# A change to a kernel

A Trainium2 kernel in raw Bass. Each change is traced through the code before it is run; then its result is given, and at the end why.

## The inputs

From the reference program:

~~~python
kernel_name = 'mk_sandwich_d1_jaxref_r8_d1d55c'
~~~

The reference program's inputs, by name, type and shape:

~~~text
L0_attn_x: float32 [4, 1024, 128]
L0_attn_W_dq: float32 [128, 32]
L0_attn_W_uq: float32 [32, 128]
L0_attn_W_dkv: float32 [128, 32]
L0_attn_W_uk: float32 [32, 128]
L0_attn_W_uv: float32 [32, 128]
L0_attn_W_o: float32 [128, 128]
L0_ffn_wqkv: float32 [2, 128, 1536]
L0_ffn_q_scale: float32 [2, 64]
L0_ffn_k_scale: float32 [2, 64]
L0_ffn_wo: float32 [2, 512, 128]
L0_ffn_ln_g: float32 [2, 128]
L0_ffn_ln_b: float32 [2, 128]
L0_ffn_w1: float32 [2, 128, 682]
L0_ffn_b1: float32 [2, 682]
L0_ffn_w2: float32 [2, 341, 128]
L0_ffn_b2: float32 [2, 128]
~~~

## The kernel

This version passes the check below. Parts that the changes do not touch are left out, as marked.

~~~python
from contextlib import ExitStack
import numpy as np
import concourse.bass as bass
from concourse import mybir
F32 = mybir.dt.float32
BF16 = mybir.dt.bfloat16
ALU = mybir.AluOpType
ACT = mybir.ActivationFunctionType
AX = mybir.AxisListType
B, S, D = 4, 1024, 128
P = 128
NT = B * S // P
TB = S // P
NCH = NT // 4
NH, DK, DC = 16, 8, 32
# ... lines 16 to 21 stand in the diff
VA = DK + 1
VPAD = 32 - VA
SCALE0 = float(1.0 / np.sqrt(np.float32(DK)))
NEG = -1e30
EPS = 1e-5
DEPTH, HEADS, DH, WIN = 2, 8, 64, 64
INNER = HEADS * DH
QK_SCALE = 8.0
KEYS = 3 * WIN
HID = int(D * 4 * 2 / 3)
HC = 114
HCS = [HC, HC, HID - 2 * HC]
def ge(eng, sem, count):
    if isinstance(count, int) and count <= 0:
        return
# ... lines 37 to 39 left out
def load_group(sp, io, sb, b, g):
    into = sb["stack_in"][g]
    q_src = io["q_parts"][b, g].rearrange("a d j n -> (a d) (j n)").unsqueeze(1).broadcast_to((3 * DK, 3, HG * S))
    k_src = io["k_parts"][b, g].rearrange("d r j n -> (d r) (j n)").unsqueeze(0).broadcast_to((3, 3 * DK, HG * S))
    sp.dma_start(sb["qs"][0:ROWS, g, :, :], q_src).then_inc(into, 16)
    sp.dma_start(sb["ks"][0:ROWS, g, :, :], k_src).then_inc(into, 16)
def project(nc, io, sb):
    with ExitStack() as ctx:
        def tile(name, shape, dt=F32):
            return ctx.enter_context(nc.sbuf_tensor(name, shape, dt))
        def sem(name):
            return ctx.enter_context(nc.semaphore(name))
# ... lines 52 to 60 left out
        rem = tile("p_rem", [P, 2, 2, 512])
        parts = sb["parts"]
        psT = ctx.enter_context(nc.psum_tensor("p_psT", [P, 2, 512], F32))
        psC = ctx.enter_context(nc.psum_tensor("p_psC", [P, 512], F32))
        psQK = ctx.enter_context(nc.psum_tensor("p_psQK", [P, 2, 512], F32))
# ... lines 66 to 68 left out
        stats_done, mean_done, var_done, rstd_done = sem("stats_done"), sem("mean_done"), sem("var_done"), sem("rstd_done")
        xn_done, xnT_done, xnT_copied = sem("xn_done"), sem("xnT_done"), sem("xnT_copied")
        down_turned, down_copied, w_done = sem("down_turned"), sem("down_copied"), sem("w_done")
        qk_done, v_done, v_copied = sem("qk_done"), sem("v_done"), sem("v_copied")
        hi_done, rem1_done, mid_done, parts_done = sem("hi_done"), sem("rem1_done"), sem("mid_done"), sem("parts_done")
        parts_out = sb["parts_out"]
        ones_set, w_copied = sem("ones_set"), sem("w_copied")
        block = ctx.enter_context(nc.Block())
        x_v = io["x"].rearrange("b (t p) c -> p (b t) c", p=P)
        @block.sync
        def _(sp):
            sp.dma_start(sb["x"][:, 0:4, :], x_v[:, 0:4, :]).then_inc(x_in[0], 16)
            sp.dma_start(sb["x"][:, 4:8, :], x_v[:, 4:8, :]).then_inc(x_in[1], 16)
            sp.wait_ge(w_in, 16 * 6)
            sp.dma_start(sb["x"][:, 8:NT, :], x_v[:, 8:NT, :]).then_inc(x_in[2], 16)
# ... lines 84 to 108 stand in the diff
                     (sb["w_uq"][0:DC, :], io["W_uq"]), (sb["w_ukv"][DC:2 * DC, 0:D], io["W_uk"]),
                     (sb["w_ukv"][DC:2 * DC, D:2 * D], io["W_uv"])]
            for dst, src in loads:
                act.dma_start(dst, src).then_inc(w_in, 16)
            def copy_xnT(c, par):
                at_least(act, xnT_done, 0, c, 1)
                at_least(act, v_done, 0, c, -1)
                act.activation(xnT[:, par, :], psT[:, par, :], ACT.Copy).then_inc(xnT_copied, 1)
            def normal(c, par):
                at_least(act, shift_done, 0, c, 1)
                at_least(act, xnT_done, 0, c, -1)
                for t in range(4):
# ... lines 121 to 126 stand in the diff
                    act.wait_ge(ones_set, 3)
                for g in range(NG):
                    src = psV[:, :].rearrange("p (t g j d) -> p g t j d", t=4, g=NG, j=HG)[:, g]
                    dst = sb["v_all"][:, g, bass.ts(c, 4), :].rearrange("p t (j a) -> p t j a", a=VA)[:, :, :, 0:DK]
                    i = act.activation(dst, src, ACT.Copy)
# ... lines 132 to 138 stand in the diff
            pool.memset(sb["eps"], EPS).then_inc(ones_set, 1)
            def powers(c, par):
                pool.wait_ge(mean_done, c + 1)
                at_least(pool, xn_done, 0, c, -1)
                pool.tensor_tensor(ve[:, par, :], mv[:, par, :, 1], sb["eps"][:, 0:4], ALU.add).then_inc(var_done, 1)
                pool.wait_ge(var_done, c + 1)
                pool.tensor_tensor(rstd[:, par, :], ve[:, par, :], sb["mhalf"][:, 0:4], ALU.pow).then_inc(rstd_done, 1)
            pool.wait_ge(ones_set, 3)
            pipelined(pool, NCH, 2, [(0, powers)])
        @block.vector
        def _(dve):
            dve.memset(sb["v_flat"], 1.0).then_inc(ones_set, 1)
            def mean(c, par):
                if isinstance(c, int) and c < 3:
                    dve.wait_ge(x_in[c], 16)
                for t in range(4):
                    i = dve.bn_stats(stats[:, par, t, :], sb["x"][:, c * 4 + t, :])
                i.then_inc(stats_done, 1)
                dve.wait_ge(stats_done, c + 1)
                at_least(dve, shift_done, 0, c, -1)
                at_least(dve, rstd_done, 0, c, -1)
                carry_wait(dve, sb)
                for t in range(4):
                    i = dve.bn_aggr(mv[:, par, t, :], stats[:, par, t, :])
                i.then_inc(mean_done, 1)
            def shifts(c, par):
                dve.wait_ge(rstd_done, c + 1)
                at_least(dve, xn_done, 0, c, -1)
# ... lines 167 to 182 stand in the diff
                    dve.tensor_copy(w_heads[:, w, :].rearrange("p (g d j) -> p g d j", g=NG, j=HG),
                                    psQK[:, w, 0:D].rearrange("p (g j d) -> p g d j", g=NG, j=HG)).then_inc(w_copied, 1)
                dve.tensor_copy(w_heads[:, 2, :], psQK[:, 1, D:2 * D]).then_inc(w_copied, 1)
            def cut_q(c, par):
                if isinstance(c, int) and c == 0:
                    copy_weights()
                cut(c, par, 0)
            def cut_k(c, par):
                cut(c, par, 1)
            pipelined(dve, NCH, 2, [(3, cut_q), (1, shifts), (0, mean), (3, cut_k)])
        @block.tensor
        def _(pe):
            pe.wait_ge(w_in, 16 * 6)
            pe.transpose(psC[0:2 * DC, 0:P], sb["w_down"], sb["ident"]).then_inc(down_turned, 1)
            pe.wait_ge(down_copied, 1)
            pe.matmul(psQK[:, 0, 0:D], w_downT[0:DC, :], sb["w_uq"][0:DC, :], start=True, stop=True)
            pe.matmul(psQK[:, 1, 0:2 * D], w_downT[DC:2 * DC, :], sb["w_ukv"][DC:2 * DC, :], start=True, stop=True).then_inc(w_done, 1)
# ... lines 200 to 205 left out
            def heads(c, par):
                if isinstance(c, int) and c == 0:
                    pe.wait_ge(w_copied, 3)
                at_least(pe, xnT_copied, 0, c, 1)
                for w in range(2):
                    if not isinstance(c, int) or c > 0:
                        pe.wait_ge(rem1_done, 2 * c + w - 1)
                    pe.matmul(psQK[:, w, :], w_heads[:, w, :], xnT[:, par, :], start=True, stop=True).then_inc(qk_done, 1)
                if not isinstance(c, int) or c > 0:
# ... lines 215 to 218 left out
            pipelined(pe, NCH, 2, [(2, transposes), (3, heads)])
# ... lines 220 to 244 left out
    before = sum(1 for s2 in range(NSTAGE) for h2 in range(2) if nm_turn_group(s2, h2) < G)
# ... lines 246 to 254 left out
def attend(nc, io, sb):
    with ExitStack() as ctx:
        def tile(name, shape, dt=F32):
            return ctx.enter_context(nc.sbuf_tensor(name, shape, dt))
        def sem(name):
            return ctx.enter_context(nc.semaphore(name))
# ... lines 261 to 272 left out
        psEb = psE[:, :, :].bitcast(BF16)
        stack_in, nm_in = sb["stack_in"], [sem("nm_in_a"), sem("nm_in_b")]
        m_ready, m_read = sem("m_ready"), sem("m_read")
        e_ready, e_read = sem("e_ready"), sem("e_read")
        masked, av_done, o_copied, rec_done = sem("masked"), sem("av_done"), sem("o_copied"), sem("rec_done")
        nm_merged, nm_step, nm_parts = sem("nm_merged"), sem("nm_step"), sem("nm_parts")
        block = ctx.enter_context(nc.Block())
        GROUPS = range(NSTAGE * NGR)
        @block.sync
        def _(sp):
            def send_maxima(s, half):
                sp.wait_ge(e_read, nm_slot(s, half) + 1)
                cols = slice(512 * half, 512 * half + 512)
                sp.dma_start(qs[ROWS:KROWS, s % NG, :, cols], nmT[:, s % 2, cols].unsqueeze(1).broadcast_to((NM, HG, 512))).then_inc(nm_in[half], 16)
            send_maxima(0, 0)
# ... lines 288 to 295 stand in the diff
                if e > 0 and e + NG - 1 < NSTAGE:
                    sp.wait_ge(av_done, e * NGR)
                    load_group(sp, io, sb, (e + NG - 1) // NG, (e + NG - 1) % NG)
                if e + 1 < NSTAGE:
                    send_maxima(e + 1, 1)
            for half in range(2):
                sp.wait_ge(nm_in[half], 16 * NSTAGE)
        @block.tensor
        def _(pe):
            def max_unit(u):
                s, (i, j, kc) = u // NMU, MAX_UNITS[u % NMU]
                g, r = s % NG, max_slot(u)
                if u % NMU == 0:
                    pe.wait_ge(stack_in[g], 32 * (s // NG + 1))
                n = min(512, (i + 1) * P - 512 * kc)
# ... lines 311 to 381 left out
        def _(act):
            def exps(G):
# ... lines 384 to 386 left out
                for j in range(HG):
                    r = exp_slot(G, j)
                    act.wait_ge(e_ready, r + 1)
                    act.activation(prob[G % NPROB][:, j, 0:w], psE[:, r % NRING, 0:w], ACT.Exp, scale=SCALE0).then_inc(e_read, 1)
            def copy_maxima(s, half):
# ... lines 392 to 394 left out
                act.activation(nmT[:, s % 2, 512 * half:512 * half + 512], psEb[0:NM, r % NRING, 0:512], ACT.Copy).then_inc(e_read, 1)
            def copy_outputs(e, qc):
# ... lines 397 to 399 left out
                act.activation(oT[:, qc, :], psO[:, qc, :], ACT.Copy).then_inc(o_copied, 1)
# ... lines 401 to 414 left out
        def _(pool):
# ... lines 416 to 419 left out
            def cut_maxima(s, half):
# ... lines 421 to 432 left out
                pool.tensor_tensor(nmr[:, half, :], whole, part[0], ALU.subtract).then_inc(nm_step, 1)
# ... lines 434 to 436 left out
                pool.tensor_tensor(part[2], nmr[:, half, :], part[1], ALU.subtract).then_inc(nm_parts, 1)
# ... lines 438 to 449 left out
        def _(dve):
            def maximum(u):
# ... lines 452 to 457 left out
                dve.tensor_reduce(nm[:, s % 2, kc, i, j:j + 1], psM[:, r % NRING, 0:n], AX.X, ALU.max, negate=True).then_inc(m_read, 1)
# ... lines 459 to 462 left out
            def outputs(e, qc):
# ... lines 464 to 470 left out
                dve.tensor_tensor(out, ps[:, :, :, 0:DK], rec[:, qc, :, :].unsqueeze(3).broadcast_to((P, 4, HG, DK)), ALU.mult).then_inc(m_read, 1)
# ... lines 472 to 481 left out
def pipelined(eng, n, ring, steps):
    deepest = max(lag for lag, _ in steps)
    def slot(s, place, whole):
        for lag, fn in steps:
            if whole or 0 <= s - lag < n:
                fn(s - lag, (place - lag) % ring)
    for s in range(n + deepest):
        slot(s, s % ring, False)
def at_least(eng, sem, base, t, k):
    if isinstance(t, int) and t + k <= 0:
        return
    eng.wait_ge(sem, base + t + k)
WINDOW_LOADS = 16 * (4 + 4 * DEPTH)
def load_window_weights(sp, io, sb):
    loads = [(sb["cos"], io["c_cos"]), (sb["sin"], io["c_sin"]), (sb["mask_w"], io["c_mask_w"]), (sb["carry"], io["c_carry"])]
    for l in range(DEPTH):
        loads += [(sb["wqkv"][:, l * 3 * INNER:(l + 1) * 3 * INNER], io["wqkv"][l]),
                  (sb["wo"][:, l * 4 * D:(l + 1) * 4 * D].rearrange("p (c n) -> p c n", n=D), io["wo"][l].rearrange("(c p) n -> p c n", p=P))]
        loads += [(sb["scales"][:, l, w, :], io[name][l:l + 1, :].broadcast_to((P, DH))) for w, name in ((0, "q_scale"), (1, "k_scale"))]
    for dst, src in loads:
        sp.dma_start(dst, src).then_inc(sb["w_in"], 16)
def load_mlp_weights(nc, sp, io, sb, layer):
# ... lines 504 to 509 left out
    with nc.allow_non_contiguous_dma("a bias to a partition each"):
        for w in range(2):
            for c in range(3):
                sp.dma_start(b1[0:HCS[c], w, c:c + 1], b1_l[w, c * HC:c * HC + HCS[c]].unsqueeze(1)).then_inc(w_in, 16)
        sp.dma_start(sb["lg"], io["ln_g"][layer].unsqueeze(1)).then_inc(w_in, 16)
        sp.dma_start(sb["lb"], io["ln_b"][layer].unsqueeze(1)).then_inc(w_in, 16)
    sp.dma_start(sb["b2"], io["b2"][bass.ds(layer, 1), :].broadcast_to((P, D))).then_inc(w_in, 16)
    sp.dma_start(sb["shift"], io["c_shift"]).then_inc(w_in, 16)
    sp.dma_start(sb["carry_m"], io["c_carry_m"]).then_inc(w_in, 16)
def mix(nc, io, sb):
    with ExitStack() as ctx:
        def tile(name, shape, dt=F32):
            return ctx.enter_context(nc.sbuf_tensor(name, shape, dt))
        def sem(name):
            return ctx.enter_context(nc.semaphore("m_" + name))
# ... lines 525 to 547 left out
        def _(pe):
# ... lines 549 to 562 left out
            pipelined(pe, NCH, 4, [(1, turn), (1, project_out)])
        @block.scalar
        def _(act):
            def copy(c, r):
                at_least(act, oT_done, 0, c, 1)
                at_least(act, a_done, 0, c, -1)
                act.activation(ocT[:, r % 2, :, :].rearrange("p t c -> p (t c)"), psT[:, r % 2, :], ACT.Copy).then_inc(oT_copied, 1)
            def stage(c, r):
                at_least(act, oT_done, 0, c, -1)
                act.activation(oc[:, r % 2, :, :], sb["o_tok"][:, bass.ts(c, 4), :], ACT.Copy).then_inc(o_staged, 1)
            def normal(w, c, p, outs, ins, done):
                at_least(act, shift_done[w], 0, c, 1)
                for t in range(4):
                    i = act.activation(outs(t), ins(t), ACT.Identity, scale=rstd[:, w, p, t:t + 1], bias=shift[:, w, p, t:t + 1])
                i.then_inc(done, 1)
            def normal_a(c, r):
                at_least(act, x1_done, 0, c, -1)
                normal(0, c, r, lambda t: an[:, r % 2, t, :], lambda t: psA[:, r, t * P:(t + 1) * P], an_done)
            def layers_input(c, r):
                normal(1, c, r, lambda t: sb["xf"][:, c * 4 + t, :], lambda t: sb["x"][:, c * 4 + t, :], xf_done)
            pipelined(act, NCH, 4, [(1, copy), (0, stage), (3, normal_a), (5, layers_input)])
        @block.gpsimd
        def _(pool):
            def powers(w):
                def fn(c, p):
# ... lines 588 to 591 left out
                    pool.tensor_tensor(rstd[:, w, p, :], ve[:, w, p, :], sb["mhalf"][:, 0:4], ALU.pow).then_inc(rstd_done[w], 1)
                return fn
            pipelined(pool, NCH, 4, [(3, powers(1)), (1, powers(0))])
        @block.vector
        def _(dve):
            def shifts(w, c, p):
                at_least(dve, rstd_done[w], 0, c, 1)
                at_least(dve, (an_done, xf_done)[w], 0, c, -3)
                dve.scalar_tensor_tensor(out=shift[:, w, p, :], in0=mv[:, w, p, :, 0], scalar=-1.0, in1=rstd[:, w, p, :],
                                         op0=ALU.mult, op1=ALU.mult).then_inc(shift_done[w], 1)
# ... lines 602 to 619 left out
                at_least(dve, an_done, 0, c, 1)
                x = sb["x"][:, bass.ts(c, 4), :]
                dve.tensor_tensor(x, x, an[:, p, :, :], ALU.add).then_inc(x1_done, 1)
                at_least(dve, x1_done, 0, c, 1)
                moments(1, c, r, lambda t: sb["x"][:, c * 4 + t, :])
            pipelined(dve, NCH, 4, [(1, moments_a), (3, residual), (4, shifts_x), (2, shifts_a)])
def window(nc, io, sb, layer):
    base = layer * NT
    with ExitStack() as ctx:
        def tile(name, shape, dt=F32):
            return ctx.enter_context(nc.sbuf_tensor(f"{name}{layer}", shape, dt))
        def sem(name):
            return sb["kept"]("w_" + name)
        wqkv, wo = sb["wqkv"], sb["wo"]
        cos, sin = tile("w_cos", [P, TB, 2, DH]), tile("w_sin", [P, TB, 2, DH])
# ... lines 635 to 648 stand in the diff
        oT = tile("w_oT", [P, 4, P])
        psQK = ctx.enter_context(nc.psum_tensor(f"w_psQK_{layer}", [P, 2, 512], F32))
        psV = ctx.enter_context(nc.psum_tensor(f"w_psV_{layer}", [P, 512], F32))
        psT = ctx.enter_context(nc.psum_tensor(f"w_psT_{layer}", [P, 2, 512], F32))
        psS = ctx.enter_context(nc.psum_tensor(f"w_psS_{layer}", [P, 2, 512], F32))
        psO = ctx.enter_context(nc.psum_tensor(f"w_psO_{layer}", [P, 512], F32))
        w_in, tables, zeroed = sb["w_in"], sem("tables"), sem("zeroed")
        xc_in = [sem("xc_in0"), sem("xc_in1")]
        vb_in = [sem(f"vb_in{r}") for r in range(4)]
        xT_done, hT_copied, carried = sem("xT_done"), sem("hT_copied"), sem("carried")
# ... lines 659 to 665 stand in the diff
        block = ctx.enter_context(nc.Block())
        def halves(eng, s, t, k):
            if isinstance(t, int) and 2 * t + k <= 0:
                return
            eng.wait_ge(s, base * 2 + t * 2 + k)
        def slots(eng, slot):
            for s in range(NT + 4):
                slot(s, s % 4, False)
        @block.sync
        def _(sp):
            def load_x(t, r):
                at_least(sp, xT_done, base, t, -1)
                sp.dma_start(xc[:, r % 2, :], sb["xf"][:, t, :]).then_inc(xc_in[r % 2], 16)
            def spread_v(t, r):
                at_least(sp, v_copied, base, t, 1)
                halves(sp, av_done, t, -4)
# ... lines 682 to 687 left out
            pipelined(sp, NT, 4, [(0, lambda t, r: None if isinstance(t, int) and t < 2 else load_x(t, r)), (2, spread_v)])
        @block.tensor
        def _(pe):
# ... lines 691 to 696 left out
            def project_qk(t, r, w):
# ... lines 698 to 701 left out
                pe.matmul(psQK[:, w, :], hT[:, r % 2, 0:P], wqkv[:, bass.ds(layer * (3 * INNER) + w * INNER, INNER)], start=True, stop=True).then_inc(qk_done, 1)
            def project_v(t, r):
                at_least(pe, v_copied, base, t, 0)
                pe.matmul(psV[:, :], hT[:, r % 2, 0:P], wqkv[:, bass.ds(layer * (3 * INNER) + 2 * INNER, INNER)], start=True, stop=True).then_inc(v_done, 1)
            def turn_qk(t, r):
                at_least(pe, unit_done, base, t, 1)
                at_least(pe, hT_copied, base, t, 4 if not isinstance(t, int) else min(4, NT - t))
                at_least(pe, pT_copied[1], base, t, -1)
                for w in range(2):
                    for c in range(4):
                        i = pe.transpose(psT[:, w, c * P:(c + 1) * P], rot[:, r % 2, w * INNER + c * P:w * INNER + (c + 1) * P], sb["ident"])
                i.then_inc(qkT_done, 1)
            def scores(t, r):
# ... lines 715 to 718 left out
                halves(pe, exp_done, t, 0)
                for w in range(2):
                    pe.matmul(psS[:, w, :].rearrange("p (c k) -> p c k", c=4), sb["ident_b"],
                              sb["mask_w"][:, t % TB, :].unsqueeze(1).broadcast_to((P, 4, P)), start=True, stop=False, skip_group_check=True)
                for c in range(4):
                    cols = slice(c * P, (c + 1) * P)
                    for w in range(2):
                        rows = slice(DH * w, DH * w + DH)
                        lower = kT[rows, p, c, :].rearrange("p (a k) -> p a k", a=3)[:, 0:3:2, :]
                        pe.matmul(psS[0:WIN, w, cols].rearrange("p (a k) -> p a k", a=2), qT[rows, p, c, 0:WIN], lower,
                                  start=False, stop=True, skip_group_check=True)
                    for w in range(2):
                        rows = slice(DH * w, DH * w + DH)
                        i = pe.matmul(psS[WIN:P, w, cols], qT[rows, p, c, WIN:P], kT[rows, p, c, 0:P], start=False, stop=True, skip_group_check=True)
                i.then_inc(s_done, 2)
            def turn_p(t, r, b):
                p = r % 2
                if b == 0:
                    at_least(pe, prob_done, base, t, 1)
                    for copied in (qT_copied, kT_copied):
                        at_least(pe, copied, base, t, 1 if isinstance(t, int) and t == NT - 1 else 2)
# ... lines 740 to 742 left out
            def values(t, r, b):
                at_least(pe, pT_copied[b], base, t, 1)
                if b == 0:
                    at_least(pe, xf_done, base, t, 0)
                    pe.wait_ge(vb_in[r], (base + t - r) * 8 + 32)
                    if not isinstance(t, int) or t > 0:
                        rb = (r - 1) % 4
                        pe.wait_ge(vb_in[rb], (base + t - 1 - rb) * 8 + 32)
                for u, src in ((0, vb[r]), (1, v[r])):
                    for i4 in range(4):
                        h = 4 * b + i4
                        c, w = h // 2, h % 2
                        i = pe.matmul(psO[DH * w:DH * w + DH, c * P + WIN * u:c * P + WIN * (u + 1)], src[:, h * DH:(h + 1) * DH],
# ... lines 756 to 791 left out
        def _(act):
            def copy_hT(t, r):
# ... lines 794 to 797 left out
                act.activation(hT[0:WIN, p, 0:P], psT[0:WIN, 0, 0:P], ACT.Copy)
                act.activation(hT[WIN:P, p, 1:P + 1], psT[WIN:P, 0, 0:P], ACT.Copy).then_inc(hT_copied, 1)
            def copy_raw(t, r):
                halves(act, qk_done, t, 2)
                for used in (t1_done, t2_done):
                    at_least(act, used, base, t, -1)
                act.activation(raw[:, r % 2, :].rearrange("p (w n) -> p w n", w=2), psQK[:, :, :], ACT.Copy).then_inc(raw_done, 1)
            def squares(t, r):
                at_least(act, raw_done, base, t, 1)
                at_least(act, ss_done, base, t, 0)
                act.activation(sq[:, :], raw[:, r % 2, :], ACT.Square).then_inc(sq_done, 1)
            def copy_v(t, r):
                at_least(act, v_done, base, t, 1)
                halves(act, av_done, t, -6)
                if not isinstance(t, int) or t >= 4:
                    act.wait_ge(vb_in[r], (base + t - r) * 8)
                act.activation(v[r][:, :], psV[:, :], ACT.Copy).then_inc(v_copied, 1)
            def copy_qT(t, r):
                at_least(act, qkT_done, base, t, 1)
                act.activation(qT[:, r % 2, :, :], psT[:, 0, :].rearrange("p (c n) -> p c n", c=4), ACT.Copy).then_inc(qT_copied, 1)
            def exps(t, r, w):
                p = r % 2
                halves(act, bias_done, t, w + 1)
# ... lines 821 to 827 stand in the diff
                halves(act, av_done, t, -1)
                act.activation(pT[:, 0, :, :], psT[:, 0, :].rearrange("p (b n) -> p b n", b=4), ACT.Copy).then_inc(pT_copied[0], 1)
            def copy_oT(t, r):
                halves(act, av_done, t, 2)
                at_least(act, y_done, base, t, 0)
                act.activation(oT[:, :, :], psO[:, :].rearrange("p (c n) -> p c n", c=4), ACT.Copy).then_inc(oT_copied, 1)
            def slot(s, r, whole):
                def runs(t):
                    return whole or 0 <= t < NT
                r2, r3 = (r - 2) % 4, (r - 3) % 4
                if runs(s):
                    copy_raw(s, r)
                if runs(s - 2):
                    copy_qT(s - 2, r2)
                if runs(s):
                    squares(s, r)
                    copy_v(s, r)
# ... lines 845 to 858 left out
        @block.gpsimd
        def _(pool):
            def rotate(t, r):
                at_least(pool, raw_done, base, t, 1)
                at_least(pool, rot_done, base, t, 0)
                out, src = (x.rearrange("p (w h u d) -> p w h u d", w=2, h=HEADS, u=2) for x in (t2[:, :], raw[:, r % 2, :]))
                for half in range(2):
                    for w in range(2):
                        tab = sin[:, t % TB, w, half * 32:half * 32 + 32].unsqueeze(1).broadcast_to((P, HEADS, 32))
                        i = pool.tensor_tensor(out[:, w, :, half, :], src[:, w, :, 1 - half, :], tab, ALU.mult)
                i.then_inc(t2_done, 1)
                at_least(pool, t1_done, base, t, 1)
                at_least(pool, t2_done, base, t, 1)
                at_least(pool, qkT_done, base, t, -1)
# ... lines 873 to 881 stand in the diff
        def _(dve):
            dve.memset(hT[WIN:P, 1, P:P + 1], 0.0).then_inc(zeroed, 1)
            dve.memset(kT[:, 1, :, :], 0.0).then_inc(zeroed, 1)
            dve.memset(vb[0][WIN:P, :], 0.0).then_inc(zeroed, 1)
            dve.wait_ge(w_in, WINDOW_LOADS)
            for w in range(2):
                sc = sb["scales"][:, bass.ds(layer, 1), w, :].broadcast_to((P, TB, DH))
                dve.tensor_tensor(cos[:, :, w, :], sb["cos"][:, :, w, :], sc, ALU.mult).then_inc(tables, 1)
                for half in range(2):
                    sc = sb["scales"][:, bass.ds(layer, 1), w, 32 - 32 * half:64 - 32 * half].broadcast_to((P, TB, 32))
                    part = slice(32 * half, 32 * half + 32)
                    dve.tensor_tensor(sin[:, :, w, part], sb["sin"][:, :, w, part], sc, ALU.mult).then_inc(tables, 1)
            dve.wait_ge(zeroed, layer * 3 + 3)
            dve.wait_ge(tables, layer * 6 + 6)
            def carry(t, r):
# ... lines 897 to 899 left out
                dve.tensor_scalar(hT[WIN:P, p, 0:1], hT[WIN:P, 1 - p, P:P + 1], sb["carry"][WIN:P, bass.ds(t % TB, 1)], None,
                                  ALU.mult).then_inc(carried, 1)
            def sums(t, r):
                at_least(dve, sq_done, base, t, 1)
                dve.tensor_reduce(ss[:, r % 2, :], sq[:, :].rearrange("p (h d) -> p h d", d=DH), AX.X, ALU.add).then_inc(ss_done, 1)
                at_least(dve, ss_done, base, t, 1)
                at_least(dve, rn_done, base, t, -1)
                dve.tensor_scalar(ssm[:, r % 2, :], ss[:, r % 2, :], 1e-24, None, ALU.max).then_inc(ssm_done, 1)
            def cosines(t, r):
                at_least(dve, raw_done, base, t, 1)
                at_least(dve, rot_done, base, t, 0)
                dve.tensor_tensor(t1[:, :].rearrange("p (w h d) -> p w h d", w=2, d=DH), raw[:, r % 2, :].rearrange("p (w h d) -> p w h d", w=2, d=DH),
                                  cos[:, t % TB, :, :].unsqueeze(2).broadcast_to((P, 2, HEADS, DH)), ALU.mult).then_inc(t1_done, 1)
            def normalise(t, r):
# ... lines 914 to 921 stand in the diff
                at_least(dve, prev_copied, base, t, 0)
                dve.tensor_copy(kT[:, p, :, 0:P], psT[:, 1, :].rearrange("p (c n) -> p c n", c=4)).then_inc(kT_copied, 1)
                halves(dve, s_done, t, -2)
                dve.tensor_copy(kT[:, p, :, P:KEYS], kT[:, 1 - p, :, WIN:P]).then_inc(prev_copied, 1)
            def maxima(t, r, w):
# ... lines 927 to 936 stand in the diff
                dve.tensor_copy(pT[:, 1, :, :], psT[:, 1, :].rearrange("p (b n) -> p b n", b=4)).then_inc(pT_copied[1], 1)
            def divide(t, r):
                p = r % 2
                halves(dve, exp_done, t, 2)
                dve.reciprocal(rden[:, p, :], den[:, p, :]).then_inc(rden_done, 1)
                at_least(dve, rden_done, base, t, 1)
                pr = prob[:, p, :, :, :].rearrange("p w c k -> p (w c) k")
                dve.tensor_tensor(pr, pr, rden[:, p, :].unsqueeze(2).broadcast_to((P, HEADS, P)), ALU.mult).then_inc(prob_done, 1)
            def residual(t, r):
                at_least(dve, y_done, base, t, 1)
                dve.tensor_tensor(sb["xf"][:, t, :], sb["xf"][:, t, :], psO[:, 0:P], ALU.add).then_inc(xf_done, 1)
            def slot(s, r, whole):
                def runs(t):
                    return whole or 0 <= t < NT
# ... lines 951 to 974 left out
def mlp(nc, io, sb, layer):
    base = layer * NCH
    with ExitStack() as ctx:
        def tile(name, shape, dt=F32):
            return ctx.enter_context(nc.sbuf_tensor(f"{name}{layer}", shape, dt))
        def sem(name):
            return sb["kept"]("f_" + name)
# ... lines 982 to 986 left out
        last = tile("f_last", [P, NCH + 1, WIN])
# ... lines 988 to 996 left out
        def units(eng, s, c, k, per=3):
            if isinstance(c, int) and per * c + k <= 0:
# ... lines 999 to 1002 left out
        def _(pe):
# ... lines 1004 to 1038 left out
            pipelined(pe, NCH, 2, [(0, shift_half), (3, down), (1, turn), (2, up)])
        @block.gpsimd
        def _(pool):
            def powers(c, r):
# ... lines 1043 to 1046 left out
                pool.tensor_tensor(rstd[:, p, :], ve[:, p, :], sb["mhalf"][:, 0:4], ALU.pow).then_inc(rstd_done, 1)
            pipelined(pool, NCH, 2, [(0, powers)])
        @block.scalar
        def _(act):
            act.wait_ge(w_in, (layer + 1) * LOADS)
            def affine(c, r):
                at_least(act, hnT_done, base, c, 1)
                units(act, u_done, c, -6, 6)
                act.activation(hT[:, r % 2, :], psT[:, :], ACT.Identity, scale=lg[:, 0:1], bias=lb[:, 0:1]).then_inc(hT_done, 1)
            def gelu(c, r):
                for m in range(3):
# ... lines 1058 to 1060 left out
                    act.activation(gate[0:M, m, :], psU[0:M, (2 * m) % 3, :], ACT.Gelu, bias=b1[0:M, 1, m:m + 1]).then_inc(gate_done, 1)
            pipelined(act, NCH, 2, [(1, affine), (2, gelu)])
        @block.vector
        def _(dve):
# ... lines 1065 to 1076 left out
            def norm(c, r):
# ... lines 1078 to 1080 left out
                for t in range(4):
                    dve.tensor_scalar(hn[:, p, t, 0:WIN], sb["xf"][:, c * 4 + t, 0:WIN], mv[:, p, t, 0:1], rstd[:, p, t:t + 1], ALU.subtract, ALU.mult)
                    i = dve.tensor_scalar(hn[:, p, t, WIN:D], psH[:, p, t * WIN:(t + 1) * WIN], mv[:, p, t, 0:1], rstd[:, p, t:t + 1], ALU.subtract, ALU.mult)
                i.then_inc(hn_done, 1)
            def gated(c, r):
                p = r % 2
                for m in range(3):
# ... lines 1088 to 1092 left out
                    dve.scalar_tensor_tensor(out=act_t[0:M, p, m, :], in0=psU[0:M, (2 * m + 1) % 3, :], scalar=b1[0:M, 0, m:m + 1],
                                             in1=gate[0:M, m, :], op0=ALU.add, op1=ALU.mult).then_inc(act_done, 1)
            def residual(c, r):
# ... lines 1096 to 1099 left out
                dve.tensor_tensor(xs, xs, b2[:, :].unsqueeze(1).broadcast_to((P, 4, D)), ALU.add).then_inc(xf_done, 1)
# ... lines 1101 to 1103 left out
            dst = last[:, 0:NCH, :].rearrange("p (b u) n -> p b u n", u=2)[:, :, 1, :]
            dve.tensor_copy(dst, src).then_inc(last_set, 2)
            dve.wait_ge(w_in, (layer + 1) * LOADS)
            pipelined(dve, NCH, 2, [(3, residual), (0, statistics), (2, gated), (0, norm)])
def last_norm(nc, io, sb):
    with ExitStack() as ctx:
        def tile(name, shape, dt=F32):
            return ctx.enter_context(nc.sbuf_tensor(name, shape, dt))
        def sem(name):
            return ctx.enter_context(nc.semaphore("l_" + name))
# ... lines 1114 to 1121 left out
        def _(sp):
            for pair in range(NCH // 2):
                for p in range(2):
                    c = pair * 2 + p
                    sp.wait_ge(y_done, c + 1)
                    sp.dma_start(out_v[:, bass.ts(c, 4), :], y[:, p, :, :]).then_inc(y_out[p], 16)
            for p in range(2):
                sp.wait_ge(y_out[p], 16 * (NCH // 2))
        @block.gpsimd
        def _(pool):
            def powers(c, r):
# ... lines 1133 to 1136 left out
                pool.tensor_tensor(rstd[:, p, :], ve[:, p, :], sb["mhalf"][:, 0:4], ALU.pow).then_inc(rstd_done, 1)
            pipelined(pool, NCH, 2, [(0, powers)])
        @block.vector
        def _(dve):
# ... lines 1141 to 1150 left out
            def finish(c, r):
                p = r % 2
                at_least(dve, rstd_done, 0, c, 1)
                for t in range(4):
                    i = dve.tensor_scalar(yn[:, p, t, :], sb["xf"][:, c * 4 + t, :], mv[:, p, t, 0:1], rstd[:, p, t:t + 1], ALU.subtract, ALU.mult)
                i.then_inc(yn_done, 1)
                at_least(dve, yn_done, 0, c, 1)
                if not isinstance(c, int) or c >= 2:
                    dve.wait_ge(y_out[p], (c - p) * 8)
                dve.tensor_tensor(y[:, p, :, :], yn[:, p, :, :], sb["x"][:, bass.ts(c, 4), :], ALU.add).then_inc(y_done, 1)
            pipelined(dve, NCH, 2, [(0, moments), (1, finish)])
def latent_attention_and_window_layers(nc, io):
    io["q_parts"] = nc.dram_tensor("q_parts", (B, NG, 3, DK, HG, S), BF16).ap()
    io["k_parts"] = nc.dram_tensor("k_parts", (B, NG, DK, 3, HG, S), BF16).ap()
    with ExitStack() as ctx:
        def tile(name, shape, dt=F32):
            return ctx.enter_context(nc.sbuf_tensor(name, shape, dt))
        sb = {
# ... lines 1169 to 1171 left out
            "mhalf": tile("mhalf", [P, 16])[:, :],
            "eps": tile("eps", [P, 16])[:, :],
            "spare": tile("spare", [P, 1])[:, :],
            "carry": tile("carry", [P, TB])[:, :],
            "xf": tile("xf_sb", [P, NT, D])[:, :, :],
            "o_tok": tile("o_tok", [P, NT, D])[:, :, :],
            "w_o": tile("w_o", [P, D])[:, :],
        }
        with ExitStack() as first:
            def early(name, shape, dt=F32):
                return first.enter_context(nc.sbuf_tensor(name, shape, dt))[:]
            sb["mask_q"] = early("mask_q", [P, P], BF16)
            sb["mask_k"] = early("mask_k", [P, P], BF16)
            sb["w_down"] = early("w_down", [P, 2 * DC])
            sb["w_uq"] = early("w_uq", [DC, D])
            sb["w_ukv"] = early("w_ukv", [2 * DC, 2 * D])
            sb["v_flat"] = early("v_all", [P, NG * NT * HG * VA + VPAD])
            sb["v_all"] = sb["v_flat"][:, 0:NG * NT * HG * VA].rearrange("p (g t a) -> p g t a", g=NG, t=NT)
# ... lines 1190 to 1197 stand in the diff
        sb["mask_w"] = tile("mask_w", [P, TB, P], BF16)[:, :, :]
        sb["wqkv"], sb["wo"] = tile("w_wqkv", [P, DEPTH * 3 * INNER])[:, :], tile("w_wo", [P, DEPTH * 4 * D])[:, :]
        sb["scales"] = tile("w_scales", [P, DEPTH, 2, DH])[:, :, :, :]
        sb["cos"], sb["sin"] = tile("cos_given", [P, TB, 2, DH])[:, :, :, :], tile("sin_given", [P, TB, 2, DH])[:, :, :, :]
        sb["w_in"], sb["f_in"] = ctx.enter_context(nc.semaphore("w_w_in")), ctx.enter_context(nc.semaphore("f_w_in"))
        sb["w1"], sb["w2"] = tile("f_w1", [P, 2 * HID])[:, :], tile("f_w2", [HC, 3, D])[:, :, :]
        sb["b1"], sb["b2"] = tile("f_b1", [HC, 2, 3])[:, :, :], tile("f_b2", [P, D])[:, :]
        sb["lg"], sb["lb"] = tile("f_lg", [P, 1])[:, :], tile("f_lb", [P, 1])[:, :]
        sb["shift"], sb["carry_m"] = tile("f_shift", [P, P])[:, :], tile("f_carry", [P, P])[:, :]
        named = {}
        def kept(name):
            if name not in named:
                named[name] = ctx.enter_context(nc.semaphore(name))
            return named[name]
# ... lines 1212 to 1217 left out
def constants():
# ... lines 1219 to 1229 left out
    mask = np.broadcast_to(ok[:, None, :], (P, TB, P)).copy()
    mask[:WIN, 0, WIN:] = False
    c["c_mask_w"] = np.where(mask, 0.0, NEG).astype(bf)
    c["c_carry"] = np.broadcast_to((np.arange(TB) > 0).astype(f), (P, TB)).copy()
# ... lines 1234 to 1236 left out
    half = np.arange(0, DH, 2, dtype=f)
    inv = (f(1.0) / np.power(f(10000.0), half / f(DH))).astype(f)
    t = np.arange(S, dtype=f)
    freqs = (t[:, None] * inv[None, :]).astype(f)
    base = ((half + f(0.4 * DH)) / f(1.4 * DH)).astype(f)
    power = ((t - f(S // 2)) / f(WIN // 2)).astype(f)
    scale = np.power(base[None, :], power[:, None]).astype(f)
    cos, sin = np.cos(freqs).astype(f), np.sin(freqs).astype(f)
    two = lambda a, b: np.concatenate([a, b], axis=-1)
    cosines = np.stack([two(cos * scale, cos * scale) * f(QK_SCALE), two(cos / scale, cos / scale)], 1)
    sines = np.stack([two(-sin * scale, sin * scale) * f(QK_SCALE), two(-sin / scale, sin / scale)], 1)
    for name, x in (("c_cos", cosines), ("c_sin", sines)):
        c[name] = np.ascontiguousarray(x.reshape(TB, P, 2, DH).transpose(1, 0, 2, 3).astype(f))
# ... lines 1250 to 1267 left out
~~~

## The check

Each version is built for the chip and then run in the instruction-level simulator with its race detector on. The run must end, and the outputs must be finite and agree with the reference within bounds. A version can fail by a data race, a semaphore race, a deadlock, NaN or inf, wrong values, a read of memory that it has not written, or a refusal by the build. The simulator fills memory that was never written with NaN and refuses most reads of bytes that still belong to an earlier tile.

## Change 1, to the kernel above

~~~diff
--- before.py
+++ after.py
@@ -16,6 +16,7 @@
 HG = 4
 NG = NH // HG
 NPAIR = 9
+PARTS = 4
 ROWS = NPAIR * DK
 NM = 3 * HG
 KROWS = ROWS + NM
@@ -84,25 +85,24 @@
             sp.dma_start(sb["ks"][ROWS:KROWS, :, :, :], io["c_sel"]).then_inc(sb["const_in"], 16)
             for dst, src in ((sb["ident_b"], io["c_ident_b"]), (sb["mask_q"], io["c_mask_q"]), (sb["mask_k"], io["c_mask_k"])):
                 sp.dma_start(dst, src).then_inc(sb["const_in"], 16)
-            def send(pair, par):
-                c = pair * 2 + par
+            def send(c):
+                pair, par, place = c // 2, c % 2, c % PARTS
                 sp.wait_ge(parts_done, 2 * c + 2)
                 cols = slice(512 * par, 512 * par + 512)
                 for a in range(3):
                     sp.dma_start(io["q_parts"][pair, :, a, :, :, cols].rearrange("g d j n -> g (d j) n"),
-                                 parts[:, par, 0, a, :]).then_inc(parts_out[par], 16)
+                                 parts[:, place, 0, a, :]).then_inc(parts_out[place], 16)
                     sp.dma_start(io["k_parts"][pair, :, :, a, :, cols].rearrange("g d j n -> (g d) j n"),
-                                 parts[:, par, 1, a, :]).then_inc(parts_out[par], 16)
-            send(0, 0)
-            send(0, 1)
-            for par in range(2):
-                sp.wait_ge(parts_out[par], 16 * 6)
+                                 parts[:, place, 1, a, :]).then_inc(parts_out[place], 16)
+            for c in range(PARTS):
+                send(c)
+            for c in range(2):
+                sp.wait_ge(parts_out[c], 16 * 6)
             sp.wait_ge(v_copied, 2)
             load_group(sp, io, sb, 0, 0)
+            for c in range(PARTS, NCH):
+                send(c)
             load_group(sp, io, sb, 0, 1)
-            for pair in range(1, NCH // 2):
-                for par in range(2):
-                    send(pair, par)
         @block.scalar
         def _(act):
             loads = [(sb["ident"], io["c_ident"]), (sb["w_down"][:, 0:DC], io["W_dq"]), (sb["w_down"][:, DC:2 * DC], io["W_dkv"]),
@@ -121,6 +121,15 @@
                     i = act.activation(xn[:, par, t, :], sb["x"][:, c * 4 + t, :], ACT.Identity,
                                        scale=rstd[:, par, t:t + 1], bias=shift[:, par, t:t + 1])
                 i.then_inc(xn_done, 1)
+            def high(c, par):
+                place = c % PARTS
+                if c >= PARTS:
+                    act.wait_ge(parts_out[place], (c // PARTS) * (16 * 6))
+                for w in range(2):
+                    if c == 0:
+                        act.wait_ge(w_copied, 3)
+                    act.wait_ge(qk_done, 2 * c + w + 1)
+                    act.activation(parts[:, place, w, 0, :], psQK[:, w, :], ACT.Copy).then_inc(hi_done, 1)
             def copy_v(c, par):
                 act.wait_ge(v_done, c + 1)
                 if isinstance(c, int) and c == 0:
@@ -132,7 +141,7 @@
                 i.then_inc(v_copied, 1)
             act.wait_ge(down_turned, 1)
             act.activation(w_downT[:, :], psC[0:2 * DC, 0:P], ACT.Copy).then_inc(down_copied, 1)
-            pipelined(act, NCH, 2, [(2, copy_xnT), (1, normal), (3, copy_v)])
+            pipelined(act, NCH, 2, [(2, copy_xnT), (3, high), (1, normal), (3, copy_v)])
         @block.gpsimd
         def _(pool):
             pool.memset(sb["mhalf"], -0.5).then_inc(ones_set, 1)
@@ -167,16 +176,13 @@
                 dve.scalar_tensor_tensor(out=shift[:, par, :], in0=mv[:, par, :, 0], scalar=-1.0, in1=rstd[:, par, :],
                                          op0=ALU.mult, op1=ALU.mult).then_inc(shift_done, 1)
             def cut(c, par, w):
-                if w == 0 and (not isinstance(c, int) or c >= 2):
-                    dve.wait_ge(parts_out[par], (c - par) * (8 * 6))
-                dve.wait_ge(qk_done, 2 * c + w + 1)
-                dve.tensor_copy(parts[:, par, w, 0, :], psQK[:, w, :]).then_inc(hi_done, 1)
+                place = c % PARTS
                 dve.wait_ge(hi_done, 2 * c + w + 1)
-                dve.tensor_tensor(rem[:, par, w, :], psQK[:, w, :], parts[:, par, w, 0, :], ALU.subtract).then_inc(rem1_done, 1)
+                dve.tensor_tensor(rem[:, par, w, :], psQK[:, w, :], parts[:, place, w, 0, :], ALU.subtract).then_inc(rem1_done, 1)
                 dve.wait_ge(rem1_done, 2 * c + w + 1)
-                dve.tensor_copy(parts[:, par, w, 1, :], rem[:, par, w, :]).then_inc(mid_done, 1)
+                dve.tensor_copy(parts[:, place, w, 1, :], rem[:, par, w, :]).then_inc(mid_done, 1)
                 dve.wait_ge(mid_done, 2 * c + w + 1)
-                dve.tensor_tensor(parts[:, par, w, 2, :], rem[:, par, w, :], parts[:, par, w, 1, :], ALU.subtract).then_inc(parts_done, 1)
+                dve.tensor_tensor(parts[:, place, w, 2, :], rem[:, par, w, :], parts[:, place, w, 1, :], ALU.subtract).then_inc(parts_done, 1)
             def copy_weights():
                 dve.wait_ge(w_done, 1)
                 for w in range(2):
@@ -288,8 +294,8 @@
             send_maxima(0, 1)
             for g in range(2, NG):
                 load_group(sp, io, sb, 0, g)
-            for par in range(2):
-                sp.wait_ge(sb["parts_out"][par], 16 * 6 * (NCH // 2))
+            for place in range(PARTS):
+                sp.wait_ge(sb["parts_out"][place], 16 * 6 * (NCH // PARTS))
             for e in range(NSTAGE):
                 if e + 1 < NSTAGE:
                     send_maxima(e + 1, 0)
@@ -635,14 +641,14 @@
         xc = tile("w_xc", [P, 2, D])
         hT = tile("w_hT", [P, 2, P + 1])
         sq = tile("w_sq", [P, 2 * INNER])
-        ss, ssm, rn = tile("w_ss", [P, 2, 16]), tile("w_ssm", [P, 2, 16]), tile("w_rn", [P, 4, 16])
+        ss, ssm, rn = tile("w_ss", [P, 2, 16]), tile("w_ssm", [P, 2, 16]), tile("w_rn", [P, 2, 16])
         raw = tile("w_raw", [P, 2, 2 * INNER])
         t1, t2 = tile("w_t1", [P, 2 * INNER]), tile("w_t2", [P, 2 * INNER])
         rot = tile("w_rot", [P, 2, 2 * INNER])
         qT, kT = tile("w_qT", [P, 2, 4, P]), tile("w_kT", [P, 2, 4, KEYS])
         v = [tile(f"w_v{r}_", [P, INNER]) for r in range(4)]
         vb = [tile(f"w_vb{r}_", [P, INNER]) for r in range(4)]
-        nmx, bias = tile("w_nmx", [P, 2, HEADS]), tile("w_bias", [P, 2, HEADS])
+        bias = tile("w_bias", [P, 2, HEADS])
         den, rden = tile("w_den", [P, 2, HEADS]), tile("w_rden", [P, 2, HEADS])
         prob = tile("w_prob", [P, 2, 2, 4, P])
         pT = tile("w_pT", [P, 2, 4, P])
@@ -659,7 +665,7 @@
         qk_done, v_done, sq_done, ss_done, ssm_done, rn_done = (sem(x) for x in ("qk_done", "v_done", "sq_done", "ss_done", "ssm_done", "rn_done"))
         v_copied, raw_done, t1_done, t2_done, rot_done, unit_done = (sem(x) for x in ("v_copied", "raw_done", "t1_done", "t2_done", "rot_done", "unit_done"))
         qkT_done, qT_copied, kT_copied, prev_copied = sem("qkT_done"), sem("qT_copied"), sem("kT_copied"), sem("prev_copied")
-        s_done, max_done, bias_done, exp_done = sem("s_done"), sem("max_done"), sem("bias_done"), sem("exp_done")
+        s_done, bias_done, exp_done = sem("s_done"), sem("bias_done"), sem("exp_done")
         rden_done, prob_done = sem("rden_done"), sem("prob_done")
         pT_done, pT_copied = [sem("pT_done0"), sem("pT_done1")], [sem("pT_copied0"), sem("pT_copied1")]
         av_done, oT_copied, y_done, xf_done = sem("av_done"), sem("oT_copied"), sem("y_done"), sem("xf_done")
@@ -821,7 +827,7 @@
                 for c in range(4):
                     n = 4 * w + c
                     i = act.activation(prob[:, p, w, c, :], psS[:, w, c * P:(c + 1) * P], ACT.Exp,
-                                       bias=bias[:, p, n:n + 1], scale=rn[:, r, 2 * c + w:2 * c + w + 1], accum_out=den[:, p, n:n + 1])
+                                       bias=bias[:, p, n:n + 1], accum_out=den[:, p, n:n + 1])
                 i.then_inc(exp_done, 1)
             def copy_pT(t, r):
                 at_least(act, pT_done[0], base, t, 1)
@@ -873,9 +879,8 @@
                 pool.tensor_tensor(rot[:, r % 2, :], t1[:, :], t2[:, :], ALU.add).then_inc(rot_done, 1)
             def norms(t, r):
                 at_least(pool, ssm_done, base, t, 1)
-                at_least(pool, unit_done, base, t, -3)
-                halves(pool, exp_done, t, -6)
-                pool.tensor_tensor(rn[:, r, :], ssm[:, r % 2, :], sb["mhalf"][:, 0:16], ALU.pow).then_inc(rn_done, 1)
+                at_least(pool, unit_done, base, t, -1)
+                pool.tensor_tensor(rn[:, r % 2, :], ssm[:, r % 2, :], sb["mhalf"][:, 0:16], ALU.pow).then_inc(rn_done, 1)
             pool.wait_ge(tables, layer * 6 + 6)
             pipelined(pool, NT, 4, [(1, norms), (0, rotate)])
         @block.vector
@@ -914,8 +919,8 @@
                 p = r % 2
                 at_least(dve, rn_done, base, t, 1)
                 at_least(dve, rot_done, base, t, 1)
-                keys = rot[:, p, INNER:2 * INNER].rearrange("p (h d) -> p h d", d=DH)
-                dve.tensor_tensor(keys, keys, rn[:, r, HEADS:2 * HEADS].unsqueeze(2).broadcast_to((P, HEADS, DH)), ALU.mult).then_inc(unit_done, 1)
+                both = rot[:, p, :].rearrange("p (h d) -> p h d", d=DH)
+                dve.tensor_tensor(both, both, rn[:, p, :].unsqueeze(2).broadcast_to((P, 16, DH)), ALU.mult).then_inc(unit_done, 1)
             def copy_kT(t, r):
                 p = r % 2
                 at_least(dve, qkT_done, base, t, 1)
@@ -927,10 +932,8 @@
                 p = r % 2
                 halves(dve, s_done, t, w + 1)
                 ns = slice(4 * w, 4 * w + 4)
-                dve.tensor_reduce(nmx[:, p, ns], psS[:, w, :].rearrange("p (c k) -> p c k", c=4), AX.X, ALU.max, negate=True).then_inc(max_done, 1)
-                halves(dve, max_done, t, w + 1)
                 halves(dve, exp_done, t, w - 3)
-                dve.tensor_tensor(bias[:, p, ns], nmx[:, p, ns], rn[:, r, w:HEADS:2], ALU.mult).then_inc(bias_done, 1)
+                dve.tensor_reduce(bias[:, p, ns], psS[:, w, :].rearrange("p (c k) -> p c k", c=4), AX.X, ALU.max, negate=True).then_inc(bias_done, 1)
             def copy_pT(t, r):
                 at_least(dve, pT_done[1], base, t, 1)
                 halves(dve, av_done, t, 0)
@@ -1190,8 +1193,8 @@
             sb["qs"] = early("a_qs", [KROWS, NG, HG, S], BF16)
             sb["ks"] = early("a_ks", [KROWS, NG, HG, S], BF16)
             sb["const_in"] = ctx.enter_context(nc.semaphore("const_in"))
-            sb["parts"] = early("p_parts", [P, 2, 2, 3, 512], BF16)
-            sb["parts_out"] = [ctx.enter_context(nc.semaphore(f"parts_out{par}")) for par in range(2)]
+            sb["parts"] = early("p_parts", [P, PARTS, 2, 3, 512], BF16)
+            sb["parts_out"] = [ctx.enter_context(nc.semaphore(f"parts_out{par}")) for par in range(PARTS)]
             sb["stack_in"] = [ctx.enter_context(nc.semaphore(f"stack_in{g}")) for g in range(NG)]
             project(nc, io, sb)
             attend(nc, io, sb)
~~~

### Trace

**Step 1. The hunks in order.**
- PARTS = 4.
- SP `send(c)`: batch c//2, columns c%2, place c%4, `parts_out[place]`. Four sends now precede the waits; load_group(0,1) moves behind sends 4 to 7.
- ACT gains `high(c, par)`: writes `parts[:, place, w, 0, :]`, reads `psQK[:, w]`, increments `hi_done`.
- ACT pipeline: (3, high) goes between copy_xnT and normal.
- DVE `cut` loses the `parts_out` and `qk_done` waits and the first copy; it indexes parts by place.
- Attend: waits on four `parts_out`.
- Window tiles and semaphores: `rn` shrinks from 4 slots to 2; `nmx` and `max_done` go.
- `exps` loses scale=rn.
- `norms`: waits unit_done at t-1 and drops the exp_done wait.
- `normalise`: scales all 16 heads.
- `maxima`: reduces straight into `bias`.
- `parts` grows to [P,4,2,3,512] BF16; four semaphores.

**Step 2. Send counts.** NT = 4·1024/128 = 32, so NCH = 8. Each send makes six DMAs, 96 in all. Place 0 carries chunks 0 and 4, place 3 carries 3 and 7, so each semaphore ends at 192. Attend waits for 16·6·(8//4) = 192. The count agrees. c=0 writes q_parts[0], columns 0:512; c=1 writes [0], 512:1024; c=4 writes [2]; c=7 writes [3], 512:1024. All batches are covered.

**Step 3. Can a load read batch 0 too early?** SP waits `parts_out[c]` at 96 for c = 0, 1 after sends 0 to 3 only. At that point semaphores 0 and 1 have received nothing but their own six DMAs, so 96 means complete. load_group(0,0) and the later load_group(0,1) both follow that wait. Sends 4 to 7 touch q_parts[2] and [3], disjoint from the batch 0 source.

**Step 4. Reuse of a place.** For c=4, ACT waits `parts_out[0]` >= (4//4)·96 = 96, all six reads of chunk 0. c=7 waits `parts_out[3]` >= 96. Could send(4) feed that wait? It needs parts_done 10, which follows hi_done 9, which follows ACT's wait; it cannot. DVE no longer waits on `parts_out` before writing planes 1 and 2. Its `dve.wait_ge(hi_done, 2 * c + w + 1)` is met only by high(c, w), issued after ACT's wait, so the order is transitive. ACT is the sole incrementer of hi_done, two per chunk, so the count is exact.

**Step 5. psQK.** Writer: PE, which increments qk_done. `high` waits 2c+w+1. DVE's subtract reads the same bank only after hi_done, when ACT's read is complete. While DVE reads bank w=0, ACT may read bank w=1, a different bank. PE overwrites bank w for chunk c after rem1_done 2c+w-1, i.e. the subtract of (c-1, w), which itself followed ACT's read. For c=0, copy_weights reads both banks; PE waits w_copied 3 before heads, and ACT waits the same. The Trainium skill's PSUM page makes even two reads on one bank × quadrant a collision, so these orders matter, and they are present.

**Step 6. `rem` and same-engine reads.** rem1 to mid keeps the `rem1_done` wait; mid to last keeps `mid_done`. `rem[par]` is rewritten two chunks later, after waits on later DVE completions in a FIFO engine. The removed hi wait on DVE's own copy is replaced by one on ACT's.

**Step 7. Does the ACT pipeline close a cycle?** Slot s runs copy_xnT(s-2), high(s-3), normal(s-1), copy_v(s-3).
- s=3: high(0) needs w_copied 3. DVE does copy_weights at the head of its slot 3, having needed only w_done and earlier slots. PE heads(0) needs xnT_copied 1, made in ACT slot 2.
- DVE cut_q(0) needs hi_done 1; shifts(2) follows. ACT normal(2) follows high(0), so it waits on shift_done 3 only after hi_done 2 is given.
- s=7: high(4) w=1 needs heads(4) w=1, hence rem1_done 8, made by cut_k(3) in DVE slot 6 from hi_done 8 in ACT slot 6. It also needs send(0), which SP issues at parts_done 2.
- SP's v_copied 2 wait comes after send(3), and copy_v(1) is in ACT slot 4. While SP sits there, highs 4 to 7 need only sends 0 to 3, already issued.
- s=10: high(7) needs send(3); issued likewise.

The rest of heads (the v matmul) is partly left out. ACT's slot s-1 copy_v precedes high(s-3), so a wait on the previous chunk's v copy would be served. No cycle appears.

**Step 8. `rn` with two slots.** Remaining printed reader: normalise. norms(t) writes rn[t%2] after unit_done base+t-1, meaning normalise(t-2) has finished. t=0 and 1 skip; t=2 waits base+1; t=31 waits base+30. exps and maxima no longer read rn, so dropping exp_done removes no needed order. As for deadlock, normalise(t-2) needs norms(t-2) and rotate(t-2), both earlier on Pool. DVE's slot order is left out; with normalise lagging 1 to 3 slots, the sums and cosines ahead of it need only Pool work issued before norms(t).

**Step 9. Scaling.** `rot` holds 1024 columns as 16 heads of 64, queries first, matching the reduction of `sq` with d=64. rn[:, p, :] has 16 values, broadcast to (P,16,64): shapes agree. turn_qk waits unit_done, so PE sees both halves scaled. rotate rewrites rot after qkT_done, unchanged. Formerly exp used rn[2c+w] with n=4w+c; the same factor now sits in q before the matmul. bias = -max of scaled scores and the default scale 1 give the same exponent. Masked entries stay at -1e30 and give exp 0.

**Step 10. bias.** Write (t,w) waits exp_done 2t+w-3, exactly exps(t-2, w). The reduce carries bias_done, so ACT's read of `psS` bank w follows DVE's read; PE's next scores wait for both exps. The output is 4 values per partition for 4 groups: legal. The printed lines keep no use of nmx or max_done; left-out ones cannot be checked.

**Step 11. Space.** parts goes from 12288 to 24576 B per partition. Printed persistent and early tiles, plus x and the identities at their evident sizes, come to about 158 KiB; project adds about 18 KiB. Attend's `prob` and others are left out (NPROB unknown), so its total cannot be formed. About 50 KiB remains of the roughly 208 usable. Semaphores: two added, one removed.

**Step 12. Weighing.** No fault was reached. The riskiest new access is DVE writing planes 1 and 2 of a reused place without its own `parts_out` wait; `dve.wait_ge(hi_done, 2 * c + w + 1)` closes it behind ACT's wait. The residual doubt is attend's unseen space. The forecast is a pass.

Verdict before the run: it passes the check (chance of passing: 87 in 100).

### Result

The version passed the check. It also gave the right result on a Trainium2 chip.

## Why change 1 passed

A near version deadlocked:

~~~text
DeadlockException: Deadlock detected!
simulate(): machine quiescent with 8 timeline(s) still parked — deadlock:
  Core 0: DVE waits for ACT, ACT waits for DVE.
  Core 0: DVE is stuck at I-370 (TensorTensor, kernel.py:181): hi_done (Sem127) is 0 and must be >= 1. ACT I-155 (Activation, kernel.py:132) would add 1, but comes 6 instructions after I-148, where ACT is stuck; 15 more instructions would add to it.
  Core 0: ACT is stuck at I-148 (EventSemaphore, just before kernel.py:121): shift_done (Sem113) is 2 and must be >= 3. DVE I-377 (TensorScalarPtr, kernel.py:176) would add 1, but comes 4 instructions after I-370, where DVE is stuck; 5 more instructions would add to it.
[cut]
~~~

From that version to this one:

~~~diff
--- before.py
+++ after.py
@@ -142,5 +142,5 @@
             act.wait_ge(down_turned, 1)
             act.activation(w_downT[:, :], psC[0:2 * DC, 0:P], ACT.Copy).then_inc(down_copied, 1)
-            pipelined(act, NCH, 2, [(2, copy_xnT), (1, normal), (3, high), (3, copy_v)])
+            pipelined(act, NCH, 2, [(2, copy_xnT), (3, high), (1, normal), (3, copy_v)])
         @block.gpsimd
         def _(pool):
~~~

The fragile place is the new loop between the two in-order engines. DVE runs `[(3, cut_q), (1, shifts), (0, mean), (3, cut_k)]`, so in slot 3 `cut_q(0)` waits for `hi_done` 1 before `shifts(2)` can raise `shift_done` to 3. That first copy was DVE's own work before; now ACT's `high` makes it. ACT's `normal(2)`, in the same slot, waits for `shift_done` 3.

The line that keeps this right is `pipelined(act, NCH, 2, [(2, copy_xnT), (3, high), (1, normal), (3, copy_v)])`. ACT issues `high(0)` first, whose needs (`w_copied` 3 and `qk_done`) do not depend on `shifts(2)`.

The near version differs only in placing `(1, normal)` before `(3, high)`. Its message shows the cycle: DVE I-370 waits for `hi_done` 1, which ACT I-155 would add, 6 instructions after ACT's stop at I-148. I-148 waits for `shift_done` 3, which DVE I-377 would add, 4 instructions after I-370. The deciding rule comes from code and message: each engine passes its waits in program order, so an increment placed behind a blocked wait never comes.

Reuse of a place holds too: for `c >= PARTS`, ACT waits 96 on `parts_out[place]`, and DVE's writes follow through `hi_done`.

The trace in hindsight. The forecast was right. Step 7 decided it: at s=3 it placed `high(0)` ahead of `normal(2)` and DVE's `cut_q(0)` ahead of `shifts(2)`, the very cycle that the near version closes. Recounted: `parts_out` ends at 2·96 = 192; `rem1_done` 8 comes from `cut_k(3)`; `exp_done` 2t+w-3 is `exps(t-2, w)`; `parts` takes 24576 bytes a partition. Step 12 named the DVE writes to a reused place as the riskiest access; that order was sound, while the near run broke the ACT step order. Steps 7, 8, 10 and 11 leaned partly on left-out lines. The pass settles the doubts about attend's space and about left-out uses of `nmx` or `max_done`.

To carry over. When one stage of a chain moves to another in-order engine, list both engines' step orders for the first slot in which all stages run, and check that neither waits for an increment that the other issues only behind its own blocked wait.
